# A change to a kernel

A Trainium2 kernel in raw Bass. Each change is traced through the code before it is run; then its result is given, and at the end why.

## The inputs

The reference program's inputs, by name, type and shape:

~~~text
x: float32 [8, 512, 512]
ctx_768: float32 [8, 512, 384]
L0_xattn_Wv: float32 [256, 512]
L0_xattn_bv: float32 [256]
L0_xattn_Wt: float32 [256, 384]
L0_xattn_bt: float32 [256]
L0_ffn_w1: float32 [2048, 512]
L0_ffn_conv_w: float32 [2048, 1, 3]
L0_ffn_conv_b: float32 [2048]
L0_ffn_w2: float32 [512, 2048]
L1_xattn_w_q: float32 [512, 512]
L1_xattn_b_q: float32 [512]
L1_xattn_w_k: float32 [384, 512]
L1_xattn_b_k: float32 [512]
L1_xattn_w_v: float32 [384, 512]
L1_xattn_b_v: float32 [512]
L1_xattn_w_o: float32 [512, 512]
L1_xattn_b_o: float32 [512]
L1_ffn_W_r: float32 [512, 512]
L1_ffn_W_k: float32 [512, 512]
L1_ffn_W_v: float32 [512, 512]
L1_ffn_mu_r: float32 [512]
L1_ffn_mu_k: float32 [512]
~~~

## The kernel

This version passes the check below. Parts that the changes do not touch are left out, as marked.

~~~python
from contextlib import ExitStack
import numpy as np
import concourse.bass as bass
from concourse import mybir
F32 = mybir.dt.float32
F16 = mybir.dt.float16
BF16 = mybir.dt.bfloat16
ALU = mybir.AluOpType
ACT = mybir.ActivationFunctionType
AX = mybir.AxisListType
P = 128
B, S, D = 8, 512, 512
DC, H0, F = 384, 256, 2048
NH, DH = 16, 32
TT = S // P
KD, KC, KH, KF = D // P, DC // P, H0 // P, F // P
# ... lines 17 to 24 left out
    def __init__(self, sem, per, by=1, base=0):
        self.sem, self.per, self.by, self.base = sem, per, by, base
    def count(self, b, k):
        return b * (self.per * self.by) + k * self.by + 1 + self.base
    def wait(self, eng, b, k):
        n = self.count(b, k)
        if isinstance(n, int) and n <= 1 + self.base:
            return
        eng.wait_ge(self.sem, n)
        if not isinstance(n, int) and eng.engine in (mybir.EngineType.Pool, mybir.EngineType.DVE, mybir.EngineType.SP):
            eng.nop(nofuse=True)
def starts():
    each = lambda names, value: {n: value for n in names.split()}
    norm = lambda batch: each("st mv z", 1 + batch * TT) | each("ve rstd", 1 + batch) | each("T", 1 + batch * KD)
    a = each("hi lo bias const ws wp wm wt raw0 raw1", 0) | norm(0) | each(
        "x cf zh zl ch cl proj pf sq ph pl norm root rec nmr dot w y add", 1)
    f = each("wd ws wt wq c tm", 0) | norm(0) | each("am r1 r2", 1) | each(
        "h y c1 g t c3 pk c2 aT am2 rs2 bc s2b u gq ga l2 res", 1) | each("nmr", 3) | each("zh zl", 1 + KD)
    s = each("hi lo b c raw0 raw1 raw2 raw3 m0", 0) | norm(1) | each("zh zl", 1 + KD) | each("ch", 1 + KC) | each("cf", 17) | each(
        "cl p qkf qkh qkl vp V mx red mT mrow sc ex pv sum dn av rc an ab ah al o res bo part xf xh xl", 1) | each(
        "shq0 shk0 shq1 shk1 shq2 shk2 shq3 shk3 md0 md1 md2 md3", 1)
    m = each("hi lo raw", 0) | norm(1) | each("zf", 1 + TT) | each("zth ztl", TT) | each("zT0 zT1 zT2 zT3", 2 * 16) | each("part xf xh xl", 1 + KD) | each(
# ... lines 47 to 50 left out
def program(nc, x_d, ctx_d, wv_d, bv_d, wt_d, bt_d, w1_d, cw_d, cb_d, w2_d,
            wq_d, bq_d, wk_d, bk_d, wvv_d, bvv_d, wo_d, bo_d, wr_d, wkk_d, wvo_d, mur_d, muk_d, out_d):
    with ExitStack() as ctx:
        X = ctx.enter_context(nc.sbuf_tensor("X", [P, B * TT * D], F32))
        ident = ctx.enter_context(nc.sbuf_tensor("ident", [P, P], F32))
        ones = ctx.enter_context(nc.sbuf_tensor("ones", [P, P], F32))
        mhalf = ctx.enter_context(nc.sbuf_tensor("mhalf", [P, TT], F32))
        pairs = [ctx.enter_context(nc.psum_tensor(f"bank{i}", [P, 2, 512], F32)) for i in range(4)]
# ... lines 59 to 66 left out
        env = dict(nc=nc, X=X, ident=ident, ones=ones, mhalf=mhalf, banks=banks, pairs=pairs, tile=tile, sems=sems)
        sm = lambda n, shape, dt=F32: ctx.enter_context(nc.sbuf_tensor("sm_" + n, shape, dt))
        env.update(zz=sm("zz", [P, 2 * KD * (S + 1)], F16), cx=sm("cx", [P, 4 * KD * S], F16),
                   wq=sm("wq", [P, 2 * KD * D], F16), wkv=sm("wkv", [P, 4 * KC * D], F16),
                   mu=sm("mu", [P, 2 * KD]), omu=sm("omu", [P, 2 * KD]))
        rows_of = lambda x, lo, hi: x[:, lo * S:hi * S].rearrange("p (c s) -> p c s", s=S)
        zz, cx = env["zz"], env["cx"]
        env.update(rows_of=rows_of, zh=rows_of(zz, 0, KD), zl=rows_of(zz, KD, 2 * KD),
                   cf=cx[:, 0:2 * KC * S].bitcast(F32).rearrange("p (c s) -> p c s", s=S),
                   ch=rows_of(cx, 2 * KC, 3 * KC), cl=rows_of(cx, 3 * KC, 4 * KC),
                   z=env["wkv"][:, 0:2 * TT * D].bitcast(F32).rearrange("p (q d) -> p q d", d=D))
        with ExitStack() as ffn:
            raw = [ffn.enter_context(nc.sbuf_tensor(n, [P, k], F32))
                   for n, k in (("w1raw", KD * F + 4 * KH * S), ("w2raw", KD * F))]
# ... lines 81 to 92 left out
            ternary_ffn(env, raw, w2_d, ctx_d, wq_d, wk_d)
        softmax_attention(env, ctx_d, bq_d, bk_d, wvv_d, bvv_d, wo_d, bo_d, wr_d, wkk_d, mur_d, muk_d)
        channel_mix(env, wvo_d, out_d)
def credit(e, env, stage):
    for n, value in starts()[stage].items():
        if value:
            e.sem_inc(env["sems"][stage][n], value)
def norm_tools(env, a, sem, tally, load=None, parts=False):
    nc, X, tile = env["nc"], env["X"], env["tile"]
    st, mv, ve, rstd, z = a["st"], a["mv"], a["ve"], a["rstd"], a["z"]
    s_st, s_mv, s_ve, s_rstd, s_z, s_T = (tally(n, per) for n, per in
                                          (("st", TT), ("mv", TT), ("ve", 1), ("rstd", 1), ("z", TT), ("T", KD)))
    def stats(e, b, q):
        if load is not None and q == 0:
            load.wait(e, b, 1)
        e.bn_stats(st[:, q, :], tile(b, q)).then_inc(s_st.sem, 1)
    def moments(e, b):
        for q in range(TT):
            s_st.wait(e, b, q + 1)
            e.bn_aggr(mv[:, q, :], st[:, q, :]).then_inc(s_mv.sem, 1)
    def normalise(e, b, tiles=range(TT)):
        if 0 in tiles:
            s_rstd.wait(e, b, 1)
            s_T.wait(e, b, 0)
        for q in tiles:
            e.tensor_scalar(z[:, q, :], tile(b, q), mv[:, q, 0:1], rstd[:, q:q + 1],
                            ALU.subtract, ALU.mult).then_inc(s_z.sem, 1)
    def vector(e, b):
        for q in range(TT):
            stats(e, b, q)
        moments(e, b)
        normalise(e, b)
    def pool(e, b):
        s_mv.wait(e, b, TT)
        s_z.wait(e, b, 0)
        e.tensor_scalar(ve[:, :], mv[:, :, 1], EPS_LN, None, ALU.add).then_inc(s_ve.sem, 1)
        s_ve.wait(e, b, 1)
        e.tensor_tensor(rstd[:, :], ve[:, :], env["mhalf"][:, :], ALU.pow).then_inc(s_rstd.sem, 1)
    def chunk(e, b, c, bank, src=None):
        for q in range(TT):
            last = e.transpose(bank[:, q * P:(q + 1) * P], (src or z)[:, q, c * P:(c + 1) * P], env["ident"][:, :])
        last.then_inc(s_T.sem, 1)
    def tensor(e, b, T, free, ready=None, src=None):
        (ready or s_z).wait(e, b, TT)
        for c in range(KD):
            free.wait(e, b, max(c - 1, 0))
            chunk(e, b, c, T[c % 2], src)
    if parts:
        return stats, moments, normalise, pool, chunk, tensor, s_T, s_z, s_rstd
    return vector, pool, tensor, s_T, s_z
def load_split(items, s_raw, s_hi, s_lo):
    def sync(e, which=range(len(items))):
        for n in which:
            src, stage, hi, lo = items[n]
            e.dma_start(stage.rearrange("p (c n) -> p c n", n=src.shape[2]), src).then_inc(s_raw[n], 16)
    def scalar(e, which=range(len(items))):
        for n in which:
            src, stage, hi, lo = items[n]
            e.wait_ge(s_raw[n], 16)
            e.activation(hi, stage, ACT.Copy, scale=WS).then_inc(s_hi, 1)
    def vector(e, which=range(len(items))):
        for n in which:
            src, stage, hi, lo = items[n]
            e.wait_ge(s_hi, n + 1)
            e.scalar_tensor_tensor(lo, stage, WS, hi, ALU.mult, ALU.subtract).then_inc(s_lo, 1)
    return sync, scalar, vector
def batches(eng, first, last, body):
    with eng.Fori(first, last) as b:
        body(b)
def cosine_attention(env, x_d, ctx_d, wv_d, bv_d, wt_d, bt_d, raw, w1_d, w2_d, cw_d, cb_d):
    nc, X, tile, banks, ident, ones = (env[k] for k in ("nc", "X", "tile", "banks", "ident", "ones"))
    with ExitStack() as ctx:
        sb = lambda n, shape, dt=F32: ctx.enter_context(nc.sbuf_tensor("a_" + n, shape, dt))
        sem = lambda n: env["sems"]["a"][n]
        a = dict(st=sb("st", [P, TT, 6]), mv=sb("mv", [P, TT, 2]), ve=sb("ve", [P, TT]), rstd=sb("rstd", [P, TT]),
                 z=env["z"])
        zh, zl, cf, ch, cl = (env[k] for k in ("zh", "zl", "cf", "ch", "cl"))
        wvh, wvl = sb("wvh", [P, KD * H0], F16), sb("wvl", [P, KD * H0], F16)
        wth, wtl = sb("wth", [P, KC * H0], F16), sb("wtl", [P, KC * H0], F16)
        bias = sb("bias", [P, 2 * KH])
# ... lines 173 to 179 stand in the diff
        cw = sb("cw", [P, 3 * KF])
        am, s1, rs1, s_am, s_r1, s_r2 = (env[k] for k in ("am", "s1", "rs1", "f_am", "f_r1", "f_r2"))
        cb, cwm, wm, wr, w1q, nround, round_c = (env[k] for k in ("cb", "cwm", "wm", "wr", "w1q", "nround", "round_c"))
        PARTS = (4, 8)
        wsum, totals = sb("wsum", [P, sum(PARTS)]), sb("total", [P, 2])
        SUMS = {1: ((0, 0), (0, 1)), 2: ((0, 2), (0, 3)), 4: ((1, 0),), 5: ((1, 1), (1, 2)), 6: ((1, 3), (1, 4)),
                B - 1: ((1, 5), (1, 6), (1, 7))}
        QUANT, STATS_AT = {3: 0, 4: 1, 5: 2, 6: 3}, 3
        T, PB, NT, NV, DB = banks[0:2] + banks[6:8], banks[2:4], banks[4], banks[5], banks[6:8] + banks[2:4]
        tally = lambda n, per, by=1: Tally(sem(n), per, by)
        s_x, s_cf = tally("x", 1, 16), tally("cf", 1, 16)
        s_hi, s_lo, s_bias, s_const, s_ws = (sem(n) for n in ("hi", "lo", "bias", "const", "ws"))
        s_raw, LOADED = [sem(f"raw{i}") for i in range(2)], 32
        s_zh, s_zl = tally("zh", KD), tally("zl", KD)
# ... lines 194 to 200 stand in the diff
        order = [*range(KH, 2 * KH), *range(KH)]
        stats, moments, normalise, ln_p, chunk, ln_t, s_T, s_z, s_rstd = norm_tools(env, a, sem, tally, s_x, parts=True)
        f_stats, f_moments, f_normalise, f_ln_p, f_chunk, _, f_T, f_z, f_rstd = \
            env["f_norm"]
        ws, wa, wvec = load_split([
            (wt_d.rearrange("(c p) n -> p c n", p=P), stage[:, KD * H0:(KD + KC) * H0], wth[:, :], wtl[:, :]),
            (wv_d.rearrange("(c p) n -> p c n", p=P), stage[:, 0:KD * H0], wvh[:, :], wvl[:, :])],
            s_raw, s_hi, s_lo)
        def steps(e, step):
            for b in range(B):
                step(b, b == B - 1)
        block = ctx.enter_context(nc.Block())
        @block.sync
        def _(e):
            e.dma_start(X[:, 0:TT * D].rearrange("p (q d) -> p q d", d=D),
                        x_d[0:S, :].rearrange("(q p) d -> p q d", p=P)).then_inc(s_x.sem, 16)
            e.dma_start(cf[:, :, :], ctx_d[0:DC, :].rearrange("(c p) s -> p c s", p=P)).then_inc(s_cf.sem, 16)
            ws(e)
            credit(e, env, "a")
            e.dma_start(bias[:, 0:KH], bv_d).then_inc(s_bias, 16)
            e.dma_start(bias[:, KH:2 * KH], bt_d).then_inc(s_bias, 16)
            e.dma_start(cw[:, :], cw_d).then_inc(s_bias, 16)
            e.dma_start(cb[:, :], cb_d).then_inc(s_bias, 16)
            credit(e, env, "f")
            def body(b):
                s_x.wait(e, b, 0)
                e.dma_start(X[:, bass.ds(b * (TT * D), TT * D)].rearrange("p (q d) -> p q d", d=D),
                            x_d[bass.ds(b * S, S), :].rearrange("(q p) d -> p q d", p=P)).then_inc(s_x.sem, 16)
                s_cl.wait(e, b, 0)
                e.dma_start(cf[:, :, :], ctx_d[bass.ds(b * DC, DC), :].rearrange("(c p) s -> p c s", p=P))\
                    .then_inc(s_cf.sem, 16)
            batches(e, 1, B, body)
        @block.gpsimd
        def _(e):
            e.memset(ident[:, :], 0.0).then_inc(s_const, 1)
            e.memset(ones[:, :], 1.0).then_inc(s_const, 1)
            e.memset(env["mhalf"][:, :], -0.5).then_inc(s_const, 1)
            e.wait_ge(s_const, 3)
            e.affine_select(out=ident[:, :], in_=ident[:, :], compare_op=ALU.not_equal, fill=1.0,
                            base=0, pattern=[[-1, P]], channel_multiplier=1).then_inc(s_const, 1)
            e.memset(nround[:, :], -ROUND).then_inc(s_const, 1)
            e.memset(round_c[:, :], ROUND).then_inc(s_const, 1)
            def context(b):
                s_ch.wait(e, b, 1)
                e.tensor_tensor(cl[:, :, :], cf[:, :, :], ch[:, :, :], ALU.subtract).then_inc(s_cl.sem, 1)
            def split(b, i):
                m = order[i]
                if i == 0:
                    s_dot.wait(e, b, 0)
                s_ph.wait(e, b, i + 1)
                e.tensor_tensor(pl[:, m, :], pf[:, m, :], ph[:, m, :], ALU.subtract).then_inc(s_pl.sem, 1)
            def add(b):
                for q in range(TT):
                    s_y.wait(e, b, q + 1)
                    e.tensor_tensor(tile(b, q), tile(b, q), y[:, q % 2, :], ALU.add).then_inc(s_add.sem, 1)
            def centre(b):
                s_rstd.wait(e, b, 1)
                e.tensor_tensor(nmr[:, :], mv[:, :, 0], rstd[:, :], ALU.mult).then_inc(s_nmr.sem, 1)
                s_nmr.wait(e, b, 1)
                e.tensor_scalar(nmr[:, :], nmr[:, :], -1.0, None, ALU.mult).then_inc(s_nmr.sem, 1)
            ln_p(e, 0)
            centre(0)
            context(0)
            def step(b, last):
                split(b, 0)
                split(b, 1)
                if not last:
                    ln_p(e, b + 1)
                    centre(b + 1)
                split(b, 2)
                split(b, 3)
                if not last:
                    context(b + 1)
                if b == STATS_AT + 1:
                    f_ln_p(e, 0)
                add(b)
            steps(e, step)
        @block.scalar
        def _(e):
            def high(b, c):
                s_proj.wait(e, b, 0)
                s_T.wait(e, b, c + 1)
                e.activation(zh[:, c, :], T[c][:, :], ACT.Copy).then_inc(s_zh.sem, 1)
            def project(b, i):
                m, bank = order[i], PB[i % 2]
                if i == 0:
                    s_pl.wait(e, b, 0)
                    s_norm.wait(e, b, 0)
                    s_dot.wait(e, b, 0)
                s_proj.wait(e, b, i + 1)
                e.activation(pf[:, m, :], bank[:, :], ACT.Identity, bias=bias[:, m:m + 1], scale=1 / WS)\
                    .then_inc(s_pf.sem, 1)
                if i < 2 * KH - 1:
                    e.activation(sq[:, m, :], bank[:, :], ACT.Square, bias=bias[:, m:m + 1], scale=1 / WS)\
                        .then_inc(s_sq.sem, 1)
                s_pf.wait(e, b, i + 1)
                e.activation(ph[:, m, :], pf[:, m, :], ACT.Copy).then_inc(s_ph.sem, 1)
                if i == 2 * KH - 1:
                    e.activation(sq[:, m, :], bank[:, :], ACT.Square, bias=bias[:, m:m + 1], scale=1 / WS)\
                        .then_inc(s_sq.sem, 1)
            def normalised(b, q):
                s_nmr.wait(e, b, 2)
                s_T.wait(e, b, 0)
                e.activation(z[:, q, :], tile(b, q), ACT.Identity, bias=nmr[:, q:q + 1], scale=rstd[:, q:q + 1])\
                    .then_inc(s_z.sem, 1)
            def context(b):
                s_cf.wait(e, b, 1)
                s_proj.wait(e, b, KH - 2 * KH)
                e.activation(ch[:, :, :], cf[:, :, :], ACT.Copy).then_inc(s_ch.sem, 1)
# ... lines 310 to 316 stand in the diff
            context(0)
            wa(e, (0,))
            for q in range(TT):
                normalised(0, q)
            wa(e, (1,))
            for c in range(KD):
                high(0, c)
            e.wait_ge(s_bias, 64)
            def rescaled(q):
                s_am.wait(e, 0, 3)
                e.activation(z[:, q, :], z[:, q, :], ACT.Copy, scale=s1[:, q:q + 1], bias=ROUND)\
                    .then_inc(s_r1.sem, 1)
            def settled(i):
                e.wait_ge(s_wt, 2 * (i + 1))
                piece = slice(i * F, (i + 1) * F)
                e.activation(w1q[:, piece], raw[0][:, piece], ACT.Copy, bias=-ROUND)
            def high_f(c):
                s_proj.wait(e, B, 0)
                f_T.wait(e, 0, c + 1)
                e.activation(zh[:, c, :], T[c][:, :], ACT.Copy).then_inc(s_zh.sem, 1)
            e.wait_ge(s_const, 6)
            for n, (r, src) in enumerate(zip(raw, (w1_d, w2_d))):
                e.dma_start(r[:, 0:KD * F].rearrange("p (c n) -> p c n", n=src.shape[1]),
                            src.rearrange("(c p) n -> p c n", p=P)).then_inc(s_raw[n], 16)
# ... lines 341 to 347 stand in the diff
                    normalised(b + 1, 1)
                else:
                    for q in range(TT):
                        rescaled(q)
                root_v(b)
                if not last:
                    normalised(b + 1, 2)
                    normalised(b + 1, 3)
                    if b in QUANT:
                        settled(QUANT[b])
                    for c in range(KD):
                        high(b + 1, c)
                else:
                    for c in range(KD):
                        high_f(c)
            steps(e, step)
        @block.vector
        def _(e):
            def low(b, c):
                s_zh.wait(e, b, c + 1)
                e.tensor_tensor(zl[:, c, :], T[c][:, :], zh[:, c, :], ALU.subtract).then_inc(s_zl.sem, 1)
            def weights(b):
                for i, k in SUMS.get(b, ()):
                    n = KD * F // PARTS[i]
                    e.wait_ge(s_raw[i], LOADED)
                    e.tensor_reduce(wsum[:, i * PARTS[0] + k:i * PARTS[0] + k + 1], raw[i][:, k * n:(k + 1) * n], AX.X, ALU.add,
                                    apply_absolute_value=True).then_inc(s_ws, 1)
            def total(i):
                e.wait_ge(s_ws, PARTS[0] if i == 0 else sum(PARTS) + 1)
                lo = i * PARTS[0]
                e.tensor_reduce(totals[:, i:i + 1], wsum[:, lo:lo + PARTS[i]], AX.X, ALU.add).then_inc(s_ws, 1)
            def weight_scale(i):
                e.wait_ge(s_wp, i + 1)
                e.tensor_scalar(wm[:, i:i + 1], NV[:, 8 + i:9 + i], 1.0 / (F * D), 1e-5, ALU.mult, ALU.max).then_inc(s_wm, 1)
                e.wait_ge(s_wm, 2 * i + 1)
                e.reciprocal(wr[:, i:i + 1], wm[:, i:i + 1]).then_inc(s_wm, 1)
                e.wait_ge(s_wm, 2 * i + 2)
            def conv_scales():
                e.wait_ge(s_bias, 64)
                e.tensor_scalar(cwm[:, :], cw[:, :], wm[:, 0:1], None, ALU.mult)
            def quantised(i):
                piece = raw[0][:, i * F:(i + 1) * F]
                e.wait_ge(s_ws, PARTS[0])
                e.tensor_scalar(piece, piece, wr[:, 0:1], 1.0, ALU.mult, ALU.min).then_inc(s_wt, 1)
                e.wait_ge(s_wt, 2 * i + 1)
                e.tensor_scalar(piece, piece, -1.0, ROUND, ALU.max, ALU.add).then_inc(s_wt, 1)
            def token_scales():
                f_z.wait(e, 0, TT)
                e.tensor_reduce(am[:, :], z[:, :, :], AX.X, ALU.max, apply_absolute_value=True).then_inc(s_am.sem, 1)
                s_am.wait(e, 0, 1)
                e.tensor_scalar(rs1[:, :], am[:, :], 1e-5, 1.0 / 127.0, ALU.max, ALU.mult).then_inc(s_am.sem, 1)
                s_am.wait(e, 0, 2)
                e.reciprocal(s1[:, :], rs1[:, :]).then_inc(s_am.sem, 1)
            def rescale(q):
                s_r1.wait(e, 0, q + 1)
                e.tensor_scalar(z[:, q, :], z[:, q, :], ROUND, rs1[:, q:q + 1], ALU.subtract, ALU.mult)\
                    .then_inc(s_r2.sem, 1)
            def low_f(c):
# ... lines 406 to 420 stand in the diff
                    .then_inc(s_w.sem, 1)
            def weigh(b, q):
                s_w.wait(e, b, q + 1)
                s_dot.wait(e, b, q + 1)
                s_add.wait(e, b, max(q - 1, 0))
                e.tensor_tensor(y[:, q % 2, :], DB[q][:, :], w[:, q % 2, :], ALU.mult).then_inc(s_y.sem, 1)
            def tokens(b):
                for q in range(TT):
                    stats(e, b, q)
                moments(e, b)
            tokens(0)
            wvec(e)
            for c in range(KD):
                low(0, c)
            def step(b, last):
                if not last:
                    tokens(b + 1)
                else:
                    s_T.wait(e, b, KD)
                    f_normalise(e, 0)
                    token_scales()
                if b == 3:
                    weight_scale(0)
                    conv_scales()
                if b in QUANT:
                    quantised(QUANT[b])
                weights(b)
                if b == 2:
                    total(0)
                if last:
                    total(1)
                reciprocals(b)
                weight(b, 0)
                weight(b, 1)
                weigh(b, 0)
                weigh(b, 1)
                weight(b, 2)
                weight(b, 3)
                weigh(b, 2)
                weigh(b, 3)
                for c in range(KD):
                    if not last:
                        low(b + 1, c)
                    else:
                        low_f(c)
                if b == STATS_AT:
                    s_add.wait(e, 0, TT)
                    for q in range(TT):
                        f_stats(e, 0, q)
                    f_moments(e, 0)
                if last:
                    weight_scale(1)
            steps(e, step)
        @block.tensor
        def _(e):
            e.wait_ge(s_const, 4)
            def project(b, i):
                m = order[i]
                v = m < KH
                if i == 0:
                    s_cl.wait(e, b, 1)
                if i == KH:
                    s_zl.wait(e, b, KD)
                    if b == 0:
                        e.wait_ge(s_lo, 2)
                if i < 2:
                    s_y.wait(e, b, i - 1)
                else:
                    s_sq.wait(e, b, i - 1)
                k, wh, wl, ih, il = (KD, wvh, wvl, zh, zl) if v else (KC, wth, wtl, ch, cl)
                for c in range(k):
                    cols = slice(c * H0 + (m % KH) * P, c * H0 + (m % KH + 1) * P)
                    e.matmul(PB[i % 2][:, :], wh[:, cols], ih[:, c, :], start=(c == 0), stop=False)
                    e.matmul(PB[i % 2][:, :], wh[:, cols], il[:, c, :], start=False, stop=False)
# ... lines 495 to 504 stand in the diff
                    s_sq.wait(e, b, 2 * KH)
                    if b == 3:
                        e.wait_ge(s_wm, 1)
                for q in tiles:
                    for m in range(KH):
                        last = e.matmul(NV[:, q:q + 1], sq[:, m, q * P:(q + 1) * P], ones[:, 0:1],
                                        start=(m == 0), stop=(m == KH - 1))
                if tiles[-1] == TT - 1:
                    last.then_inc(s_norm.sem, 1)
            def dots_high(b, q):
                if q == 0:
                    s_y.wait(e, b, 0)
                    s_ph.wait(e, b, 2 * KH)
                    s_pl.wait(e, b, KH)
                rows = slice(q * P, (q + 1) * P)
                for m in range(KH):
                    e.matmul(DB[q][:, :], ph[:, m, rows], ph[:, KH + m, :], start=(m == 0), stop=False)
                    e.matmul(DB[q][:, :], ph[:, m, rows], pl[:, KH + m, :], start=False, stop=False)
            def dots_low(b, q):
                if q == 0:
                    s_pl.wait(e, b, 2 * KH)
                rows = slice(q * P, (q + 1) * P)
                for m in range(KH):
                    last = e.matmul(DB[q][:, :], pl[:, m, rows], ph[:, KH + m, :], start=False, stop=(m == KH - 1))
                last.then_inc(s_dot.sem, 1)
            def total(i):
                e.wait_ge(s_ws, sum(PARTS) + 2 if i else PARTS[0] + 1)
                s_root.wait(e, B - 1 if i else 2, 2)
                e.matmul(NV[:, 8 + i:9 + i], ones[:, :], totals[:, i:i + 1], start=True, stop=True).then_inc(s_wp, 1)
            def transposed(b, c, prev=None):
                if c == 0:
                    if b == B:
                        s_r2.wait(e, 0, TT)
                    else:
                        s_z.wait(e, b, TT)
                if prev is not None and c < 2:
                    s_zl.wait(e, prev, c + 1)
                if prev is not None and c >= 2:
                    s_y.wait(e, prev, c - 1)
                (f_chunk if b == B else chunk)(e, 0 if b == B else b, c, T[c])
            for c in range(KD):
                transposed(0, c)
            e.wait_ge(s_lo, 1)
            def step(b, last):
                for i in range(2 * KH):
# ... lines 550 to 560 stand in the diff
                    dots_low(b, q)
                if last:
                    total(1)
                for c in range(KD):
                    transposed(b + 1, c, b)
            steps(e, step)
def ternary_ffn(env, raw, w2_d, ctx_d, wq_d, wk_d):
    nc, X, banks, ident, ones = (env[k] for k in ("nc", "X", "banks", "ident", "ones"))
    tile = lambda b, q: env["tile"](0 if isinstance(b, int) and b == B else b, q)
    with ExitStack() as ctx:
        sb = lambda n, shape, dt=F32: ctx.enter_context(nc.sbuf_tensor("f_" + n, shape, dt))
        sem = lambda n: env["sems"]["f"][n]
        tally = lambda n, per, by=1: Tally(sem(n), per, by)
        z, mv, rstd = (env["f"][k] for k in ("z", "mv", "rstd"))
        am, s1, rs1, s_am, s_r1, s_r2 = (env[k] for k in ("am", "s1", "rs1", "f_am", "f_r1", "f_r2"))
        w1q, cb, cwm, wm, wr, nround, round_c = (env[k] for k in ("w1q", "cb", "cwm", "wm", "wr", "nround", "round_c"))
        w2q = sb("w2q", [P, KF * D], F16)
        w1raw, w2raw = raw
        NG, NQ = 8, 8
        pairs = w1raw[:, KD * F // 2:].rearrange("p (j s i) -> p j s i", s=S, i=2)
        gq = w2raw[:, 0:NQ * S].rearrange("p (j s) -> p j s", s=S)
        whole16 = w2raw[:, 0:NQ * S].bitcast(F16).rearrange("p (j s t) -> p j s t", s=S, t=2)
        others = w2raw[:, NQ * S:].rearrange("p (j s i) -> p j s i", s=S, i=2)
        zz, wq, wkv, cf, ch = (env[k] for k in ("zz", "wq", "wkv", "cf", "ch"))
        zh = lambda odd, c: (zz, wq)[odd][:, c * S:(c + 1) * S]
        zl = lambda odd, c: (zz, wq)[odd][:, (KD + c) * S:(KD + c + 1) * S]
        raw_q = w1q[:, 0:2 * KD * D].bitcast(F32)
        raw_k = w1q[:, 2 * KD * D:2 * (KD + KC) * D].bitcast(F32)
        next_h = (wq[:, 0:KD * D], wkv[:, 0:KC * D])
        next_l = (wq[:, KD * D:2 * KD * D], wkv[:, KC * D:2 * KC * D])
        nmr = sb("nmr", [P, TT])
        am2, q2, s2, rs2 = sb("am2", [P, TT]), sb("q2", [P, TT]), sb("s2", [P, TT]), sb("rs2", [P, 2, TT])
        slot32 = lambda x, k: env[x][:, 2 * k * S:2 * (k + 1) * S].bitcast(F32)
        part, top, s2b = slot32("cx", 2), slot32("cx", 6), slot32("cx", 7)
        NY, NTP = 4, 3
        ORDER = tuple(range(NG, KF)) + tuple(range(NG))
        SCALED = (7, 8, 8, 9, 10, 10, 11, 12, 13, 14, 15, 15, 16, 17, 18, 19)
        SECOND = (15, 16, 16, 17, 18, 18, 19, 20, 20, 21, 21, 22, 23, 23, 24, 25)
        DIRECT = (2, 3, 7, 9, 13, 14)
        NSPLIT = KF - len(DIRECT)
        BY_ACT = (0, 1, 2, 4, 5, 6, 7, 8, 10, 11, 12, 14)
        GROUPS = ((0, NG), (NG, 14), (14, KF))
        SHIFT = 1536.0
        RAISE = ROUND + 0x6600
        y = [slot32("wkv", 4), slot32("wkv", 5), slot32("cx", 0), slot32("cx", 1)]
        t = env["cx"][:, 2 * KC * S:4 * KC * S].bitcast(F32).rearrange("p (n s) -> p n s", s=S)
        shift = sb("shift", [P, 1])
        ident16, nshift, w2sum = sb("ident16", [P, P], F16), sb("nshift", [P, P], F16), sb("w2sum", [P, D], F16)
        HB, AB, OB = banks[0:3], banks[3], banks[4:8]
        NHB = len(HB)
        s_wd, s_ws, s_wt, s_wq, s_c = (sem(n) for n in ("wd", "ws", "wt", "wq", "c"))
        s_zh, s_zl = tally("zh", KD), tally("zl", KD)
        s_h, s_y, s_c1, s_g = (tally(n, KF) for n in ("h", "y", "c1", "g"))
        s_t, s_c3, s_pk = tally("t", NSPLIT), tally("c3", NSPLIT), tally("pk", 2 * len(GROUPS) - 1)
        s_c2 = tally("c2", len(DIRECT))
        s_aT, s_am2, s_rs2, s_bc, s_s2b = (tally(n, k) for n, k in
                                                 (("aT", 1), ("am2", 3), ("rs2", 1), ("bc", 1), ("s2b", 1)))
        s_u, s_gq = tally("u", KF), tally("gq", KF - len(BY_ACT))
        s_nmr, s_ga = tally("nmr", 2), tally("ga", len(BY_ACT))
        s_l2, s_res = tally("l2", KF + TT - 1), tally("res", TT)
        s_tm = sem("tm")
        stats, moments, normalise, ln_p, chunk, ln_t, s_T, s_z, s_rstd = env["f_norm"]
        def g(odd, j):
            return (others if odd and j < NG else pairs)[:, j // 2, :, j % 2]
        nsplit = lambda j: sum(i not in DIRECT for i in range(j))
        ndirect = lambda j: sum(i in DIRECT for i in range(j))
        on_act = lambda r: r in BY_ACT
        nact = lambda r: sum(i < r for i in BY_ACT)
        hb = lambda odd, j: HB[(j + odd) % NHB][:, :]
        first_bank = lambda c: banks[3 - c % 2]
        zbank = lambda c: OB[c - 1] if c else AB
        in_step = lambda when, j: [r for r in range(KF) if when(r) == j]
        dve_step = lambda r: SCALED[r] + 1
        act_step = lambda r: SCALED[r] + 2
        def rounded(e, b, r):
            if on_act(r):
                s_ga.wait(e, b, nact(r + 1))
            else:
                s_gq.wait(e, b, r + 1 - nact(r + 1))
        def slot(e, b, r):
# ... lines 641 to 669 left out
        def _(e):
# ... lines 671 to 682 left out
            def centre(b):
                s_rstd.wait(e, b, 1)
                e.tensor_tensor(nmr[:, :], mv[:, :, 0], rstd[:, :], ALU.mult).then_inc(s_nmr.sem, 1)
                s_nmr.wait(e, b, 1)
                e.tensor_scalar(nmr[:, :], nmr[:, :], -1.0, None, ALU.mult).then_inc(s_nmr.sem, 1)
# ... lines 688 to 706 left out
        def _(e):
# ... lines 708 to 740 left out
            def normalised(b, q):
                s_nmr.wait(e, b, 2)
                s_T.wait(e, b, 0)
                e.activation(z[:, q, :], tile(b, q), ACT.Identity, bias=nmr[:, q:q + 1], scale=rstd[:, q:q + 1])\
# ... lines 745 to 789 left out
            e.activation(ident16[:, :], ident[:, :], ACT.Copy).then_inc(s_c, 1)
# ... lines 791 to 808 left out
        def _(e):
# ... lines 810 to 816 left out
            def token_scales(b):
# ... lines 818 to 822 left out
                e.reciprocal(s1[:, :], rs1[:, :]).then_inc(s_am.sem, 1)
# ... lines 824 to 859 left out
            def scales(b):
# ... lines 861 to 867 left out
                e.reciprocal(s2[:, :], q2[:, :]).then_inc(s_am2.sem, 1)
# ... lines 869 to 939 left out
        def _(e):
# ... lines 941 to 949 left out
            def maxima(b):
                s_pk.wait(e, b, s_pk.per)
                for q in range(TT):
                    last = e.transpose(AB[:, q * P:(q + 1) * P], top[:, q * P:(q + 1) * P], ident[:, :])
                last.then_inc(s_aT.sem, 1)
            def spread(b):
                s_am2.wait(e, b, 3)
                for q in range(TT):
                    last = e.matmul(AB[:, q * P:(q + 1) * P], s2[:, q:q + 1].to_broadcast([P, P]), ident[:, :],
# ... lines 959 to 1021 left out
def softmax_attention(env, ctx_d, bq_d, bk_d, wv_d, bv_d, wo_d, bo_d, wr_d, wkk_d, mur_d, muk_d):
    nc, X, tile, banks, pairs, ident, ones = (env[k] for k in ("nc", "X", "tile", "banks", "pairs", "ident", "ones"))
# ... lines 1024 to 1039 left out
    with ExitStack() as ctx:
        sb = lambda n, shape, dt=F32: ctx.enter_context(nc.sbuf_tensor("s_" + n, shape, dt))
        sem = lambda n: env["sems"]["s"][n]
        tally = lambda n, per, by=1: Tally(sem(n), per, by)
# ... lines 1044 to 1405 left out
        def _(e):
# ... lines 1407 to 1415 left out
            def reciprocals(b, m, i, n):
                s_dn.wait(e, b, 8 * (m + 1))
                e.reciprocal(DEN[:, i * n:(i + 1) * n], DEN[:, i * n:(i + 1) * n]).then_inc(s_rc.sem, 1)
# ... lines 1419 to 1495 left out
        def _(e):
# ... lines 1497 to 1539 left out
            def rows(b, m):
                s_ex.wait(e, b, 16 * m - 3)
                e.wait_ge(s_red.sem, s_red.count(b, 2 * TT * (m + 1)))
                e.transpose(MX[0][0:4 * TT, 0:P], mx[:, :, :].rearrange("p h q -> p (h q)"), ident[:, :]).then_inc(s_mT.sem, 1)
# ... lines 1544 to 1562 left out
            def denominators(b, m, p):
# ... lines 1564 to 1566 left out
                for h in range(4):
                    e.matmul(DEN[h * DH:(h + 1) * DH, :], ones[:, 0:DH], E[:, SLOT[2 * p] + h, :], start=(p == 0), stop=(p == 1))\
# ... lines 1569 to 1669 left out
            for h in range(4):
                e.matmul(DEN[h * DH:(h + 1) * DH, :], ones[:, 0:DH], E[:, SLOT[2] + h, :], start=False, stop=False)
            attend(B - 1, NG - 1, TT - 1)
            for h in range(4):
                e.matmul(DEN[h * DH:(h + 1) * DH, :], ones[:, 0:DH], E[:, SLOT[3] + h, :], start=False, stop=True)\
# ... lines 1675 to 1686 left out
def channel_mix(env, wvo_d, out_d):
    nc, X, tile, banks, ident = (env[k] for k in ("nc", "X", "tile", "banks", "ident"))
    with ExitStack() as ctx:
        sb = lambda n, shape, dt=F32: ctx.enter_context(nc.sbuf_tensor("m_" + n, shape, dt))
        sem = lambda n: env["sems"]["m"][n]
        tally = lambda n, per, by=1: Tally(sem(n), per, by)
# ... lines 1693 to 1971 left out
~~~

## The check

Each version is built for the chip and then run in the instruction-level simulator with its race detector on. The run must end, and the outputs must be finite and agree with the reference within bounds. A version can fail by a data race, a semaphore race, a deadlock, NaN or inf, wrong values, a read of memory that it has not written, or a refusal by the build. The simulator fills memory that was never written with NaN and refuses most reads of bytes that still belong to an earlier tile. The race detector takes semaphore waits and drains, with what follows from them, as order. Queue order serves between TensorE's matmuls and transposes, except in the row-tile case below; on another engine it does not order a compute instruction's write after an earlier compute instruction's read, whatever the distance. It also counts as data races, when nothing orders them, two engines on one PSUM bank and 32-partition quadrant, reads included; two matmuls from different row tiles of one tiling mode into one bank and quadrant; and two Pool instructions in which different Q7 cores both read or both write the same 16 partitions, the cores being counted from each operand's start partition. A wait on an engine's compute instruction covers its earlier compute instructions. Most reads of SBUF or PSUM bytes last written under another tensor's name are refused, padding included.

## Change 1, to the kernel above

~~~diff
--- before.py
+++ after.py
@@ -173,7 +173,7 @@
         stage = raw[0][:, KD * F:]
         pf, sq = (stage[:, k * 2 * KH * S:(k + 1) * 2 * KH * S].rearrange("p (m s) -> p m s", s=S) for k in range(2))
         ph, pl = (env["rows_of"](env["wq"], k * 2 * KH, (k + 1) * 2 * KH) for k in range(2))
-        nt, nmr = sb("nt", [P, S]), sb("nmr", [P, TT])
+        nt, rt, nmr = sb("nt", [P, TT]), sb("rt", [P, TT]), sb("nmr", [P, TT])
         nv, rv = sb("nv", [P, TT]), sb("rv", [P, TT])
         w, y = sb("w", [P, 2, S]), sb("y", [P, 2, S])
         z, mv, rstd = a["z"], a["mv"], a["rstd"]
@@ -194,7 +194,7 @@
         s_ch, s_cl = tally("ch", 1), tally("cl", 1)
         s_proj, s_pf, s_sq = tally("proj", 2 * KH), tally("pf", 2 * KH), tally("sq", 2 * KH)
         s_ph, s_pl = tally("ph", 2 * KH), tally("pl", 2 * KH)
-        s_norm, s_root, s_rec = tally("norm", 2), tally("root", 2), tally("rec", 2)
+        s_norm, s_root, s_rec = tally("norm", 3), tally("root", 2), tally("rec", 2)
         s_nmr = tally("nmr", 2)
         s_wp, s_wm, s_wt = (sem(n) for n in ("wp", "wm", "wt"))
         s_dot, s_w, s_y, s_add = tally("dot", TT), tally("w", TT), tally("y", TT), tally("add", TT)
@@ -310,7 +310,7 @@
             def root_t(b):
                 s_rec.wait(e, b, 0)
                 s_norm.wait(e, b, 1)
-                e.activation(nt[:, :], NT[:, :], ACT.Sqrt).then_inc(s_root.sem, 1)
+                e.activation(nt[:, :], NV[:, TT:2 * TT], ACT.Sqrt).then_inc(s_root.sem, 1)
             def root_v(b):
                 s_norm.wait(e, b, 2)
                 e.activation(nv[:, :], NV[:, 0:TT], ACT.Sqrt).then_inc(s_root.sem, 1)
@@ -341,7 +341,8 @@
             def step(b, last):
                 for i in range(2 * KH):
                     project(b, i)
-                root_t(b)
+                    if i == 2 * KH - 2:
+                        root_t(b)
                 if not last:
                     context(b + 1)
                     normalised(b + 1, 0)
@@ -406,15 +407,16 @@
                 s_zh.wait(e, B, c + 1)
                 e.tensor_tensor(zl[:, c, :], T[c][:, :], zh[:, c, :], ALU.subtract).then_inc(s_zl.sem, 1)
             def reciprocals(b):
-                s_w.wait(e, b, 0)
+                s_norm.wait(e, b, 0)
                 s_root.wait(e, b, 1)
-                e.reciprocal(NT[:, :], nt[:, :]).then_inc(s_rec.sem, 1)
+                e.reciprocal(rt[:, :], nt[:, :]).then_inc(s_rec.sem, 1)
                 if b == B - 1:
                     for q in range(TT):
                         rescale(q)
                 s_root.wait(e, b, 2)
                 e.reciprocal(rv[:, :], nv[:, :]).then_inc(s_rec.sem, 1)
                 s_rec.wait(e, b, 2)
+                s_norm.wait(e, b, 3)
             def weight(b, q):
                 s_y.wait(e, b, q - 1)
                 e.tensor_scalar(w[:, q % 2, :], NT[:, :], rv[:, q:q + 1], 1.0 / EPS_DEN, ALU.mult, ALU.min)\
@@ -495,10 +497,19 @@
                     last = e.matmul(PB[i % 2][:, :], wl[:, cols], ih[:, c, :], start=False, stop=(c == k - 1))
                 last.then_inc(s_proj.sem, 1)
             def norms_t(b):
+                s_root.wait(e, b, 0)
+                s_sq.wait(e, b, KH)
+                for q in range(TT):
+                    for m in range(KH):
+                        last = e.matmul(NV[:, TT + q:TT + q + 1], sq[:, KH + m, q * P:(q + 1) * P], ones[:, 0:1],
+                                        start=(m == 0), stop=(m == KH - 1))
+                last.then_inc(s_norm.sem, 1)
+            def spread_t(b):
+                s_rec.wait(e, b, 1)
                 s_w.wait(e, b, 0)
-                s_sq.wait(e, b, KH)
-                for m in range(KH):
-                    last = e.matmul(NT[:, :], ones[:, :], sq[:, KH + m, :], start=(m == 0), stop=(m == KH - 1))
+                for q in range(TT):
+                    last = e.matmul(NT[:, q * P:(q + 1) * P], rt[:, q:q + 1].to_broadcast([P, P]), ident[:, :],
+                                    start=True, stop=True)
                 last.then_inc(s_norm.sem, 1)
             def norms_v(b, tiles):
                 if tiles[0] == 0:
@@ -550,11 +561,13 @@
                     project(b, i)
                     if b == 3 and i == 0:
                         total(0)
-                norms_t(b)
+                    if i == 2 * KH - 2:
+                        norms_t(b)
                 dots_high(b, 0)
                 dots_high(b, 1)
                 norms_v(b, (0, 1))
                 norms_v(b, (2, 3))
+                spread_t(b)
                 dots_high(b, 2)
                 dots_high(b, 3)
                 for q in range(TT):
~~~

### Trace

1. The diff, hunk by hunk.
   - Buffers: `nt` shrinks from [P, S] to [P, TT], and a new `rt` [P, TT] F32 appears in SBUF.
   - `s_norm` goes from 2 to 3 increments a batch.
   - `root_t` reads `NV[:, TT:2 * TT]` (bank 5, columns 4 to 7) instead of `NT` (bank 4).
   - The ScalarE step calls `root_t(b)` after `project(b, 2)` instead of after `project(b, 3)`.
   - DVE `reciprocals` writes `rt` instead of `NT`. It waits `s_norm(b, 0)` in place of `s_w(b, 0)`, and adds `s_norm(b, 3)`.
   - TensorE `norms_t` writes columns 4 to 7 of `NV`, waiting `s_root(b, 0)` and `s_sq(b, KH)`. A new `spread_t` writes `NT` from `rt` and `ident`, waiting `s_rec(b, 1)` and `s_w(b, 0)`.
   - The TensorE step calls `norms_t` after `project(b, 2)`, and `spread_t` after `norms_v`.

2. Values. KH = 2, so `order` = [2, 3, 0, 1]. The t halves `sq[:, 2]` and `sq[:, 3]` come from i = 0 and 1. `norms_t` puts in `NV[j, 4+q]` the sum over m and k of `sq[k, KH + m, q*128 + j]`, which is the squared norm of token q*128+j. `spread_t` then gives `NT[i, q*128+j]` = sum over k of rt[k, q] * ident[k, j] = rt[j, q]. This is the value the old `NT` held. The shapes fit: stationary [128, 128], moving [128, 128], output 128 columns in bank 4. Each q of `NT` is a single start/stop group.

3. Accumulation bits in bank 5. The Trainium skill's PSUM page says a first matmul clears the bits of the whole bank in the quadrants it writes. Each column's m = 0, m = 1 pair is issued back to back, so no other start falls inside a group. Finished columns keep their data.

4. Counts of `s_norm`. `starts()` credits 1. `count(b, k)` = 3b + k + 1. At b = 0 the marks are 2 (norms_t), 3 (norms_v), 4 (spread_t). At b = 3 they are 11, 12, 13, and at b = 7 they are 23, 24, 25. The issue order on TensorE matches these marks. `root_v` waits 3b+3, after `norms_v`. The ScalarE wait `s_norm(b, 0)` in `project` now covers all three of b-1, so overwriting `sq` stays guarded.

5. Does the early `root_t` deadlock? It waits for `norms_t(b)`, which needs TensorE `project(b, 2)` and two squares. TensorE `project(b, 2)` waits `s_sq(b, 1)`. Both squares (i = 0, 1) are issued on ScalarE before `root_t`. `project(b, 3)` on TensorE needs `s_sq(b, 2)`, also already issued. `spread_t` waits `s_rec(b, 1)`, which needs `root_t` and the DVE work before it, and none of that needs `spread_t(b)`. In the last step `f_normalise` and `token_scales` depend on `s_T(7, KD)`, which was issued in step 6. No cycle appears.

6. Reuse of `rt`, `nt` and `NT`. DVE overwrites `rt` after `s_norm(b, 0)` = 3b+1, so `spread_t(b-1)` has read it. At b = 0 that wait returns at once and there is no earlier reader. `nt` is overwritten after `s_rec(b, 0)`. `NT` is rewritten after `s_w(b, 0)`, so all four `weight(b-1, q)` reads are over, and `weight(b, 0)` reads after `s_norm(b, 3)`. Those lines close the three reuses.

7. Does ScalarE's read of `NV[:, 4:8]` meet `norms_v` writing columns 0 to 3 of the same bank? `norms_v` waits `s_sq(b, 2 * KH)`. The fourth square is issued on ScalarE in `project(b, 3)`, after `root_t(b)`, and a wait on it covers the earlier instructions. Against the previous batch, `norms_t` waits `s_root(b, 0)` = 2b+1, which covers `root_v(b-1)`. ScalarE and TensorE are thus kept apart on bank 5.

8. Bank 5 has a third user. DVE `weight_scale(0)` at b = 3 waits `s_wp` >= 1 and reads `NV[:, 8:9]`, then increments `s_wm`. TensorE writes that column in `total(0)`, after `project(3, 0)`. The guard before the next write to the bank was in `norms_v`: `if b == 3: e.wait_ge(s_wm, 1)`. In the old order `norms_v(3)` was the first write of bank 5 after `total(0)`, since `norms_t` wrote bank 4. Now `norms_t(3)` writes bank 5 ahead of it. Its waits are `s_root(3, 0)` = 7 and `s_sq(3, 2)` = 15 only. Does another path bring in the DVE read?

9. TensorE in step 3 runs `project(3, 0)`, `total(0)`, `project(3, 1)`, `project(3, 2)`, `norms_t(3)`. The DVE waits on that path:
   - `s_ws` >= 5 from DVE `total(0)` in step 2;
   - `s_zl(3, KD)` from `low(3, c)` at the end of DVE step 2;
   - `s_y` marks of batch 2.

   DVE `weight_scale(0)` stands in step 3, after `tokens(4)`, so none of these covers it.

10. Through ScalarE: `s_sq(3, 2)` covers `project(3, 0)` and `project(3, 1)`. They wait on `s_pl(3, 0)`, `s_norm(3, 0)`, `s_dot(3, 0)`, `s_proj` and `s_pf`. Earlier on that queue, `normalised(3, q)` rests on `s_nmr(3, 2)`, which goes back to DVE `tokens(3)` of step 2. `settled(QUANT[3])`, which waits on DVE's step-3 output, comes after `root_v(3)`. Through Pool, `s_cl(3, 1)` rests on `context(3)`, in Pool step 2. No path reaches the step-3 DVE read. In the other direction, `weight_scale(0)` waits only `s_wp` and earlier DVE work, so it is not after `norms_t(3)` either.

11. So the DVE read of bank 5, column 8, and the TensorE writes of bank 5, columns 4 to 7, are unordered in all four quadrants. The columns differ, but the PSUM page states that disjoint columns of one bank and quadrant still collide. The ScalarE read in `root_t(3)` follows only `norms_t(3)` and is equally unordered with the DVE read. For i = 1 the case differs: `total(1)` comes after the last `norms_v` and waits `s_root(7, 2)`, with no later norm in this stage.

12. Weighing. Arithmetic, counts, buffer reuse and progress hold. The missing order at b = 3 between `weight_scale(0)` and `norms_t(3)` is structural: no semaphore path joins them in either direction, so the detector has grounds on any timing. The values would probably be right, because the columns are disjoint. The forecast is a data race in the form of a PSUM bank conflict on bank 5.

Verdict before the run: it fails with a data race (chance of passing: 5 in 100).

### Result

The version failed with a data race.

~~~text
PsumBankConflict: PSUM bank conflict (core 0): PE WRITE(bank2) and the earlier DVE READ(bank2) both use PSUM bank 5, partitions 0-31, and nothing orders them: the earlier instruction is DVE instruction #94 and engine PE is only synchronized with DVE instructions through #85.
Prior Instruction I-1056 : DVE TensorScalarPtr wait:S[a_wp]>=1 out=[dt.float32@f_wm_set:[[2, 128], [1, 1]]] in=[dt.float32@bank2_set+520:[[1024, 128], [1, 1]], 0.00000095367431640625, 0.00001] op0=AluOpType.mult reverse0=False op1=AluOpType.max reverse1=False apply_transpose=False is_tensor_scalar_addr=False is_scalar_tensor_tensor=False is_tensor_tensor_scan=False negate_second_output=False  update:S[a_wm]++1
Current Instruction I-1791 :  PE Matmult wait:S[a_sq]>=15 out=[dt.float32@bank2_set+516:[[1024, 128], [1, 1]]] in=[dt.float32@ones_set:[[128, 128], [1, 1]], dt.float32@w1raw_set+11264:[[12288, 128], [1, 128]]] start_tensor_calc=True stop_tensor_calc=False tile_size=(128, 128) tile_position=(0, 0) 
~~~

## Trying a fix

Steps 8 to 11 found it: DVE #94 is `weight_scale(0)` reading `NV[:, 8:9]` (+520), and PE's write at +516 with `a_sq` >= 15 is `norms_t(3)`, column 4, bank 5. The existing `s_wm` guard in `norms_v` comes too late; `norms_t(3)` needs it.

~~~diff
--- before.py
+++ after.py
@@ -498,4 +498,6 @@
                 last.then_inc(s_proj.sem, 1)
             def norms_t(b):
+                if b == 3:
+                    e.wait_ge(s_wm, 1)
                 s_root.wait(e, b, 0)
                 s_sq.wait(e, b, KH)
~~~

The wait puts every bank 5 write of `norms_t(3)`, and through `s_norm` the read in `root_t(3)`, after the DVE read. `weight_scale(0)` needs only `total(0)`, issued earlier on TensorE, and DVE work that depends on nothing behind `norms_t(3)`, so no cycle appears. No count or buffer changes. `rv` reuse stays covered by `weigh(b-1, 3)`. The remaining risk is a hidden fault in the new spread or in lines left out. Chance of passing: 91 in 100.

The patched version passed the check.

The pass confirms that the wait, alone, removes the conflict and adds no deadlock under the check; the patched version was not run on a chip. It cures the fault: `norms_t(3)`, and `root_t(3)` through `s_norm`, now follow the DVE read. Given up is the overlap at b = 3, with DVE work up to that read, of `norms_t` and of the TensorE work queued behind it and ahead of `norms_v`: `project(3, 3)`, `dots_high(3, 0)` and `dots_high(3, 1)`. The later copy of the wait in `norms_v` is now redundant.

## Why change 1 failed

The rule is that two engines on one PSUM bank and quadrant need an order between them even at disjoint columns; the check counts it, and the Trainium skill's PSUM page states it for the chip. Before the change `norms_t` wrote bank 4, so `norms_v(3)`, with its guard, was the first bank 5 write after `total(0)`. If the two overlap in time, a chip raises `PSUM_COLLISION` and the read can return wrong data.

The trace in hindsight. The forecast was right. Step 8 decided it by finding the third user of bank 5 and the guard left behind in `norms_v`; steps 9 and 10 closed the other paths, and step 11 named the reported pair. The counts in steps 4, 8 and 9 hold when recounted. The result bears out that the DVE work of step 2 does not cover the read. Step 10 says too much of `s_sq(3, 2)`: in `project(3, 1)` the square is issued before the `s_pf` wait and the `ph` copy, so the mark does not cover those two; its conclusion stands. Step 12's guess that the values would probably be right because the columns are disjoint does not hold for a chip: a read that collides with a write in the same bank and quadrant can return wrong data at disjoint columns too. Step 11's second pair, the ScalarE read in `root_t(3)` against the DVE read, was not reported by the run; in the patched version it is ordered too, since `root_t(3)` waits for `norms_t(3)`. The steps take the numbering of `banks` from a left-out line; the message confirms it for `NV`, bank 5.

To carry over. When a PSUM write moves to another bank or earlier on its queue, list every user of the new bank in the quadrants written, one-off readers at other columns included, and check that the wait guarding each of them still stands before the first write.
